# A change to a kernel

A Trainium2 kernel in raw Bass. Each change is traced through the code before it is run; then its result is given, and at the end why.

## The inputs

The reference program's inputs, by name, type and shape:

~~~text
x: float32 [1, 16, 2048, 2048]
L0_conv_qw1: float32 [1, 2048, 1, 2, 16]
L0_conv_qw2: float32 [1, 2048, 1, 2, 16]
L0_conv_kw1: float32 [1, 2048, 1, 2, 16]
L0_conv_kw2: float32 [1, 2048, 1, 2, 16]
L0_conv_qdd: float32 [1, 2048, 1, 16]
L0_conv_kdd: float32 [1, 2048, 1, 16]
L0_conv_w: float32 [1, 16, 16]
L1_conv_qw1: float32 [1, 2048, 1, 2, 16]
L1_conv_qw2: float32 [1, 2048, 1, 2, 16]
L1_conv_kw1: float32 [1, 2048, 1, 2, 16]
L1_conv_kw2: float32 [1, 2048, 1, 2, 16]
L1_conv_qdd: float32 [1, 2048, 1, 16]
L1_conv_kdd: float32 [1, 2048, 1, 16]
L1_conv_w: float32 [1, 16, 16]
L2_conv_w: float32 [1, 16, 16]
L2_conv_qw1: float32 [1, 2048, 1, 2, 16]
L2_conv_qw2: float32 [1, 2048, 1, 2, 16]
L2_conv_kw1: float32 [1, 2048, 1, 2, 16]
L2_conv_kw2: float32 [1, 2048, 1, 2, 16]
L2_conv_qdd: float32 [1, 2048, 1, 16]
L2_conv_kdd: float32 [1, 2048, 1, 16]
L3_conv_qw1: float32 [1, 2048, 1, 2, 16]
L3_conv_qw2: float32 [1, 2048, 1, 2, 16]
L3_conv_kw1: float32 [1, 2048, 1, 2, 16]
L3_conv_kw2: float32 [1, 2048, 1, 2, 16]
L3_conv_qdd: float32 [1, 2048, 1, 16]
L3_conv_kdd: float32 [1, 2048, 1, 16]
L3_conv_w: float32 [1, 16, 16]
~~~

## The kernel

This version passes the check below.

~~~python
from contextlib import ExitStack
import concourse.bass as bass
from concourse import mybir
F32 = mybir.dt.float32
ALU = mybir.AluOpType
ACT = mybir.ActivationFunctionType
P = 128
C = 16
L = 4
RANK = 2
T = S = 2048
G8 = P // C
TC = 256
SC = P
TG = TC // G8
SG = SC // G8
CHUNKS = T // TC
PAIRS = S // SC // 2
FREE = C * TC
BANK = 512
UNITS = FREE // BANK
AG = BANK // P
BG = BANK // TC
MIX_BANKS = 4
BX_BANKS = 2
TR_BANKS = 2
STAGE = 4
DMA = 16
HALF = 16
A_UNITS = L * TG // HALF
RAW = HALF * C * RANK
COEF = HALF * (RANK + 1)
KS = 2 * RANK * C + C
POOL_C = 12
HK_OPS = RANK * (C - 1)
K2_OPS = RANK * C - POOL_C - 1
V_SLOTS = 4
B_STEPS, A_STEPS = 4, 5
class Step:
    def __init__(self, it, k, ch, pr, first=False, last=False, chunk_end=False):
        self.it, self.k, self.ch, self.pr = it, k, ch, pr
        self.first, self.last, self.chunk_end = first, last, chunk_end
        self.has_m, self.has_e = not (last and k == 4), not first
        self.m_slot, self.e_slot = k % 2, (k + 1) % 2
        self.m_layer = 0 if k in (0, 1, 4) else 2
        self.e_layer = 1 if k in (1, 2) else 3
        self.parity = k % 2
        self.tr_extra = UNITS * {0: 0, 1: 0, 2: 1, 3: 3, 4: 5}[k]
    def count(self, per_step, extra=0):
        return self.it * (4 * per_step) + (per_step * self.k + extra)
    def transposed(self, extra=0):
        return self.it * (6 * UNITS) + (self.tr_extra + extra)
    def pairs(self, per_pair, extra=0):
        return self.it * per_pair + extra
def build_program(nc, x_t, x_s, q_second, q_coef, k_second, k_coef, k_scalars, w, shapes, out):
    with ExitStack() as ctx:
        def sb(name, cols):
            return ctx.enter_context(nc.sbuf_tensor(name, [P, cols], F32))
        def sem(name):
            return ctx.enter_context(nc.semaphore(name))
        by_t = [sb(f"by_t{x}", FREE) for x in "ab"]
        by_s = [sb(f"by_s{x}", FREE) for x in "ab"]
        pixels = [sb(f"pixels{x}", FREE) for x in "ab"]
        stage = sb("stage", STAGE * BANK)
        a_table = [sb(f"a_table{l}", TG * P) for l in range(L)]
        b_table = [sb(f"b_table{j}", SG * P) for j in range(2)]
        b_second = [sb(f"b_second{j}", RAW) for j in range(2)]
        b_coef = [sb(f"b_coef{j}", COEF) for j in range(2)]
        a_second = [sb(f"a_second{j}", RAW) for j in range(2)]
        a_coef = [sb(f"a_coef{j}", COEF) for j in range(2)]
        rank_terms = sb("rank_terms", RAW)
        diag_terms = sb("diag_terms", HALF * C)
        compact = sb("compact", HALF * C)
        hk = sb("hk", 2 * RANK * TC)
        v = sb("v", V_SLOTS * TC)
        kscal = [sb(f"kscal{j}", KS) for j in range(2)]
        w_eye = sb("w_eye", L * C)
        consts = sb("consts", P + 2 * G8 + 2 * C)
        ident = consts[:, 0:P]
        same_t = consts[:, P:P + G8]
        same_s = consts[:, P + G8:P + 2 * G8]
        eye_t = consts[:, P + 2 * G8:P + 2 * G8 + C]
        eye_s = consts[:, P + 2 * G8 + C:]
        mix_psum = [ctx.enter_context(nc.psum_tensor(f"mix_psum{i}", [P, BANK], F32)) for i in range(MIX_BANKS)]
        bx_psum = [ctx.enter_context(nc.psum_tensor(f"bx_psum{i}", [P, BANK], F32)) for i in range(BX_BANKS)]
        tr_psum = [ctx.enter_context(nc.psum_tensor(f"tr_psum{i}", [P, BANK], F32)) for i in range(TR_BANKS)]
        consts_in = sem("consts_in")
        by_t_in = [sem(f"by_t_in_{x}") for x in "ab"]
        by_s_in = [sem(f"by_s_in_{x}") for x in "ab"]
        by_s_moved = [sem(f"by_s_moved_{x}") for x in "ab"]
        bx_moved = [sem(f"bx_moved{j}") for j in range(STAGE)]
        stored = [sem(f"stored_{x}") for x in "ab"]
        b_raw_in = [sem(f"b_raw_in{j}") for j in range(2)]
        a_raw_in = [sem(f"a_raw_in{j}") for j in range(2)]
        kscal_in = [sem(f"kscal_in{j}") for j in range(2)]
        transposed = sem("transposed")
        bx_ready = sem("bx_ready")
        mixed = sem("mixed")
        by_t_copied = sem("by_t_copied")
        bx_staged = sem("bx_staged")
        hk_begun = sem("hk_begun")
        scaled = sem("scaled")
        v_ready = sem("v_ready")
        hk_added = sem("hk_added")
        added = sem("added")
        k2_added = sem("k2_added")
        v_added = sem("v_added")
        e_complete = sem("e_complete")
        w_eye_ready = sem("w_eye_ready")
        a_table_step = sem("a_table_step")
        b_table_step = sem("b_table_step")
        b_built = sem("b_built")
        a_built = sem("a_built")
        block = ctx.enter_context(nc.Block())
        def channel(slot, c):
            return pixels[slot][:, c * TC:(c + 1) * TC]
        def pixel_unit(slot, u):
            return pixels[slot][:, :].rearrange("s (q g) -> s q g", g=TG)[:, :, u * AG:(u + 1) * AG]
        def hk_of(step, i):
            j = step.parity * RANK + i
            return hk[:, j * TC:(j + 1) * TC]
        def k1(step, i, c):
            j = i * C + c
            return kscal[step.parity][:, j:j + 1]
        def k2(step, i, c):
            j = (RANK + i) * C + c
            return kscal[step.parity][:, j:j + 1]
        def kdd(step, c):
            return kscal[step.parity][:, 2 * RANK * C + c:2 * RANK * C + c + 1]
        def for_all_steps(eng, body, prologue):
            prologue()
            def pair(ch, pr, chunk_end=False, last=False):
                it = eng.snap(ch * PAIRS + pr) if not (isinstance(ch, int) and isinstance(pr, int)) else ch * PAIRS + pr
                for k in (1, 2, 3, 4):
                    body(Step(it, k, ch, pr, last=last, chunk_end=chunk_end))
            with eng.Fori(0, CHUNKS - 1) as ch:
                with eng.Fori(0, PAIRS - 1) as pr:
                    pair(ch, pr)
                pair(ch, PAIRS - 1, chunk_end=True)
            with eng.Fori(0, PAIRS - 1) as pr:
                pair(CHUNKS - 1, pr)
            pair(CHUNKS - 1, PAIRS - 1, last=True)
        step0 = Step(0, 0, 0, 0, first=True)
        @block.sync
        def _(sp):
            def load_by_t(slot, it):
                nc.sync.dma_start(by_t[slot][:, :], x_t[bass.ds(it * 2 + slot, 1)].rearrange("a p f -> (a p) f")
                                  ).then_inc(by_t_in[slot], DMA)
            def load_by_s(slot, it):
                nc.sync.dma_start(by_s[slot][:, :], x_s[bass.ds(it * 2 + slot, 1)].rearrange("a p f -> (a p) f")
                                  ).then_inc(by_s_in[slot], DMA)
            def load_b_raw(parity, half_layer, slot, pr):
                j = (pr * 2 + slot) * 2 + half_layer
                src = k_second[bass.ds(j, 1)].rearrange("a s f -> (a s) f").unsqueeze(1).to_broadcast([G8, C, RAW])
                nc.sync.dma_start(b_second[parity][:, :], src).then_inc(b_raw_in[parity], DMA)
                nc.sync.dma_start(b_coef[parity][:, :], k_coef[bass.ds(j, 1)].rearrange("a p f -> (a p) f")
                                  ).then_inc(b_raw_in[parity], DMA)
            def load_kscal(parity, half_layer, slot, pr):
                j = (pr * 2 + slot) * 2 + half_layer
                nc.sync.dma_start(kscal[parity][:, :], k_scalars[bass.ds(j, 1)].rearrange("a p f -> (a p) f")
                                  ).then_inc(kscal_in[parity], DMA)
            def move_bx(st):
                m = st.m_slot
                for u in range(UNITS):
                    sp.wait_ge(bx_staged, st.count(UNITS, u + 1))
                    for h in range(BG):
                        g = u * BG + h
                        src = stage[:, (u % STAGE) * BANK + h * TC:(u % STAGE) * BANK + (h + 1) * TC]
                        dst = pixels[m][g * G8:(g + 1) * G8, :].rearrange("s (c t) -> s c t", c=C)
                        nc.sync.dma_start(dst, src).then_inc(bx_moved[u % STAGE], DMA)
            def move_by_s(st):
                e = st.e_slot
                for g in range(SG):
                    src = pixels[e][g * G8:(g + 1) * G8, :].rearrange("s (c t) -> s c t", c=C)
                    nc.sync.dma_start(by_s[e][:, g * TC:(g + 1) * TC], src).then_inc(by_s_moved[e], DMA)
            def body(st):
                k = st.k
                nxt = 0 if st.chunk_end or st.last else st.pr + 1
                raw = {1: (1, 1, st.pr), 2: (0, 0, nxt), 3: (0, 1, nxt), 4: (1, 0, nxt)}[k]
                if k == 1 or (k <= 3 and not st.last):
                    sp.wait_ge(b_built, st.count(1, 1))
                    load_b_raw(st.parity, *raw)
                if not (st.last and k == 4):
                    src = {1: (0, 1, st.pr), 2: (1, 0, st.pr), 3: (1, 1, st.pr), 4: (0, 0, nxt)}[k]
                    sp.wait_ge(hk_added, st.count(HK_OPS, 1 - HK_OPS))
                    load_kscal(1 - st.parity, *src)
                if k == 3 and not st.last:
                    sp.wait_ge(bx_ready, st.count(UNITS))
                    load_by_s(0, st.it + 1)
                if k == 4 and not st.last:
                    sp.wait_ge(bx_ready, st.count(UNITS))
                    load_by_s(1, st.it + 1)
                    sp.wait_ge(stored[0], st.pairs(DMA, DMA))
                    load_by_t(0, st.it + 1)
                if st.has_m:
                    move_bx(st)
                sp.wait_ge(e_complete, st.count(1))
                e = st.e_slot
                if st.e_layer == 1:
                    move_by_s(st)
                else:
                    nc.sync.dma_start(out[bass.ds(st.it * 2 + e, 1)].rearrange("a p f -> (a p) f"),
                                      pixels[e][:, :]).then_inc(stored[e], DMA)
                if k == 4 and not st.last:
                    load_by_t(1, st.it + 1)
                if k == 4:
                    sp.wait_ge(stored[1], st.pairs(DMA, DMA))
                    if st.last:
                        sp.wait_ge(stored[0], st.pairs(DMA, DMA))
                    else:
                        load_b_raw(st.parity, *raw)
            def prologue():
                nc.sync.dma_start(consts[:, :], shapes).then_inc(consts_in, DMA)
                nc.sync.dma_start(w_eye[:, :], w.unsqueeze(1).to_broadcast([C, G8, L * C])).then_inc(consts_in, DMA)
                load_b_raw(0, 0, 0, 0)
                load_b_raw(1, 0, 1, 0)
                load_kscal(1, 0, 0, 0)
                load_by_s(0, 0)
                load_by_t(0, 0)
                load_by_s(1, 0)
                load_by_t(1, 0)
                sp.wait_ge(b_built, 1)
                load_b_raw(0, 1, 0, 0)
                move_bx(step0)
            for_all_steps(sp, body, prologue)
        @block.tensor
        def _(pe):
            def transposes(st, slot, first_unit):
                for u in range(UNITS):
                    pe.wait_ge(by_t_copied, st.transposed(first_unit + u + 1))
                    for g in range(AG):
                        src = pixel_unit(slot, u)[:, :, g]
                        last = nc.tensor.matmul(tr_psum[u % TR_BANKS][:, g * P:(g + 1) * P], src, ident,
                                                is_transpose=True, start=True, stop=True)
                    last.then_inc(transposed, 1)
            def b_products(st):
                m = st.m_slot
                if st.m_layer == 0:
                    pe.wait_ge(by_s_in[m], (st.pairs(DMA, DMA * (2 if st.k == 4 else 1))))
                else:
                    pe.wait_ge(by_s_moved[m], st.pairs(SG * DMA, SG * DMA))
                pe.wait_ge(b_built, st.count(1, 1))
                for u in range(UNITS):
                    if not (st.first and u < BX_BANKS):
                        pe.wait_ge(bx_staged, st.count(UNITS, u + 1 - BX_BANKS))
                    for h in range(BG):
                        g = u * BG + h
                        last = nc.tensor.matmul(bx_psum[u % BX_BANKS][:, h * TC:(h + 1) * TC],
                                                b_table[st.parity][:, g * P:(g + 1) * P],
                                                by_s[m][:, g * TC:(g + 1) * TC], start=True, stop=True)
                    last.then_inc(bx_ready, 1)
            def a_products(st, slot, layer, unit0, tr_units):
                for u in range(UNITS):
                    if tr_units is not None:
                        pe.wait_ge(by_t_copied, st.transposed(tr_units + u + 1 + TR_BANKS))
                    if not (st.first and u < MIX_BANKS):
                        pe.wait_ge(added, st.count(2 * UNITS, unit0 + u + 1 - MIX_BANKS))
                    for g in range(AG):
                        j = u * AG + g
                        last = nc.tensor.matmul(mix_psum[u % MIX_BANKS][:, g * P:(g + 1) * P],
                                                by_t[slot][:, j * P:(j + 1) * P],
                                                a_table[layer][:, j * P:(j + 1) * P], start=True, stop=True)
                    last.then_inc(mixed, 1)
            def wait_a_table(st, layer, next_chunk=False):
                pe.wait_ge(a_built, st.ch * A_UNITS + (A_UNITS * next_chunk + 2 * (layer + 1)))
            def body(st):
                pe.wait_ge(added, st.count(2 * UNITS, -UNITS))
                transposes(st, st.e_slot, 0)
                if st.m_layer == 2:
                    pe.wait_ge(e_complete, st.count(1, -1))
                    transposes(st, st.m_slot, UNITS)
                if st.has_m:
                    b_products(st)
                wait_a_table(st, st.e_layer)
                a_products(st, st.e_slot, st.e_layer, -UNITS, 0)
                if st.has_m:
                    wait_a_table(st, st.m_layer, next_chunk=st.chunk_end and st.k == 4)
                    if st.m_layer == 0:
                        pe.wait_ge(by_t_in[st.m_slot], st.pairs(DMA, DMA * (2 if st.k == 4 else 1)))
                    a_products(st, st.m_slot, st.m_layer, 0, UNITS if st.m_layer == 2 else None)
            def prologue():
                pe.wait_ge(consts_in, 2 * DMA)
                b_products(step0)
                wait_a_table(step0, 0)
                pe.wait_ge(by_t_in[0], DMA)
                a_products(step0, 0, 0, 0, None)
            for_all_steps(pe, body, prologue)
        @block.scalar
        def _(act):
            def copy_transposes(st, slot, first_unit, after=None):
                for u in range(UNITS):
                    act.wait_ge(transposed, st.transposed(first_unit + u + 1))
                    nc.scalar.activation(by_t[slot][:, u * BANK:(u + 1) * BANK], tr_psum[u % TR_BANKS][:, :],
                                         ACT.Copy).then_inc(by_t_copied, 1)
                    if after:
                        after(u)
            def stage_bx(st, after=None):
                for u in range(UNITS):
                    act.wait_ge(bx_ready, st.count(UNITS, u + 1))
                    if not (st.first and u < STAGE):
                        act.wait_ge(bx_moved[u % STAGE], st.count(2 * BG * DMA, (u // STAGE) * BG * DMA))
                    nc.scalar.activation(stage[:, (u % STAGE) * BANK:(u % STAGE + 1) * BANK], bx_psum[u % BX_BANKS][:, :],
                                         ACT.Copy).then_inc(bx_staged, 1)
                    if after:
                        after(u)
            def scale_by_kdd(st, c):
                if c:
                    act.wait_ge(hk_added, st.count(HK_OPS, RANK * c - HK_OPS))
                ch = channel(st.e_slot, c)
                nc.scalar.activation(ch, ch, ACT.Copy, scale=kdd(st, c)).then_inc(scaled, 1)
            def body(st):
                act.wait_ge(kscal_in[st.parity], st.pairs(2 * DMA, DMA * {1: 1, 2: 1, 3: 2, 4: 2}[st.k]))
                act.wait_ge(added, st.count(2 * UNITS, -UNITS))
                for i in range(RANK):
                    nc.scalar.activation(hk_of(st, i), channel(st.e_slot, 0), ACT.Copy,
                                         scale=k1(st, i, 0)).then_inc(hk_begun, 1)
                copy_transposes(st, st.e_slot, 0)
                pending = list(range(C))
                def some(n):
                    def run(u):
                        for _ in range(n):
                            if pending:
                                scale_by_kdd(st, pending.pop(0))
                    return run
                if st.m_layer == 2:
                    copy_transposes(st, st.m_slot, UNITS, some(1))
                if st.has_m:
                    stage_bx(st, some(1 if st.m_layer == 2 else 2))
                some(C)(0)
                for c in range(POOL_C):
                    if c == 0:
                        act.wait_ge(hk_added, st.count(HK_OPS))
                    act.wait_ge(v_added, st.count(POOL_C, c + 1 - POOL_C))
                    j = c % V_SLOTS
                    nc.scalar.activation(v[:, j * TC:(j + 1) * TC], hk_of(st, 1), ACT.Copy,
                                         scale=k2(st, 1, c)).then_inc(v_ready, 1)
            def prologue():
                act.sem_inc(by_t_copied, TR_BANKS)
                stage_bx(step0)
            for_all_steps(act, body, prologue)
        @block.vector
        def _(dve):
            def add_mixed(st, slot, unit0, u):
                dve.wait_ge(mixed, st.count(2 * UNITS, unit0 + u + 1))
                dst = pixel_unit(slot, u)
                src = mix_psum[u % MIX_BANKS][:, :].rearrange("s (g q) -> s q g", g=AG)
                nc.vector.tensor_tensor(dst, src, dst, ALU.add).then_inc(added, 1)
            def bx_in_pixels(st):
                for j in range(STAGE):
                    dve.wait_ge(bx_moved[j], st.count(2 * BG * DMA, 2 * BG * DMA))
            def body(st):
                e = st.e_slot
                dve.wait_ge(kscal_in[st.parity], st.pairs(2 * DMA, DMA * {1: 1, 2: 1, 3: 2, 4: 2}[st.k]))
                dve.wait_ge(added, st.count(2 * UNITS, -UNITS))
                for c in range(1, C):
                    for i in range(RANK):
                        j = RANK * (c - 1) + i
                        if c == 1:
                            dve.wait_ge(hk_begun, st.count(RANK, i + 1 - RANK))
                        else:
                            dve.wait_ge(hk_added, st.count(HK_OPS, j - 1 - HK_OPS))
                        nc.vector.scalar_tensor_tensor(out=hk_of(st, i), in0=channel(e, c), scalar=k1(st, i, c),
                                                       in1=hk_of(st, i), op0=ALU.mult, op1=ALU.add
                                                       ).then_inc(hk_added, 1)
                dve.wait_ge(scaled, st.count(C))
                for u in range(UNITS):
                    add_mixed(st, e, -UNITS, u)
                terms = [(c, 0) for c in range(C)] + [(c, 1) for c in range(POOL_C, C)]
                units = list(range(UNITS)) if st.has_m else []
                dve.wait_ge(hk_added, st.count(HK_OPS))
                dve.wait_ge(added, st.count(2 * UNITS))
                for n, (c, i) in enumerate(terms[:-1]):
                    if i == 1:
                        dve.wait_ge(k2_added, st.count(K2_OPS, c + 1 - K2_OPS))
                    nc.vector.scalar_tensor_tensor(out=channel(e, c), in0=hk_of(st, i), scalar=k2(st, i, c),
                                                   in1=channel(e, c), op0=ALU.mult, op1=ALU.add
                                                   ).then_inc(k2_added, 1)
                    if n % 2 and n >= 3 and units:
                        if units[0] == 0:
                            bx_in_pixels(st)
                        add_mixed(st, st.m_slot, 0, units.pop(0))
                for u in units:
                    add_mixed(st, st.m_slot, 0, u)
                dve.wait_ge(k2_added, st.count(K2_OPS))
                dve.wait_ge(v_added, st.count(POOL_C, V_SLOTS))
                c, i = terms[-1]
                nc.vector.scalar_tensor_tensor(out=channel(e, c), in0=hk_of(st, i), scalar=k2(st, i, c),
                                               in1=channel(e, c), op0=ALU.mult, op1=ALU.add).then_inc(e_complete, 1)
            def prologue():
                bx_in_pixels(step0)
                for u in range(UNITS):
                    add_mixed(step0, 0, 0, u)
            for_all_steps(dve, body, prologue)
        @block.gpsimd
        def _(pool):
            def build_compact(second, coef, eye, w, step, before):
                grid = compact[:, :].rearrange("p (g c) -> p g c", c=C)
                diag = diag_terms[:, :].rearrange("p (g c) -> p g c", c=C)
                terms = rank_terms[:, :].rearrange("p (g i c) -> p g i c", i=RANK, c=C)
                nc.gpsimd.tensor_tensor(
                    rank_terms[:, :].rearrange("p (g c) -> p g c", c=C),
                    second[:, :].rearrange("p (g c) -> p g c", c=C),
                    coef[:, 0:HALF * RANK].unsqueeze(2).to_broadcast([P, HALF * RANK, C]), ALU.mult).then_inc(step, 1)
                pool.wait_ge(step, before + 1)
                nc.gpsimd.tensor_tensor(grid, terms[:, :, 0, :], terms[:, :, 1, :], ALU.add).then_inc(step, 1)
                nc.gpsimd.tensor_tensor(
                    diag, eye.unsqueeze(1).to_broadcast([P, HALF, C]),
                    coef[:, HALF * RANK:].unsqueeze(2).to_broadcast([P, HALF, C]), ALU.mult).then_inc(step, 1)
                pool.wait_ge(step, before + 3)
                nc.gpsimd.tensor_tensor(grid, grid, diag, ALU.add).then_inc(step, 1)
                pool.wait_ge(step, before + 4)
                if w is not None:
                    nc.gpsimd.tensor_tensor(grid, grid, w.unsqueeze(1).to_broadcast([P, HALF, C]),
                                            ALU.add).then_inc(step, 1)
                    pool.wait_ge(step, before + 5)
                return grid
            def build_b_table(parity, before):
                grid = build_compact(b_second[parity], b_coef[parity], eye_s, None, b_table_step, before)
                nc.gpsimd.tensor_tensor(
                    b_table[parity][:, :].rearrange("p (g s c) -> p g s c", s=G8, c=C),
                    grid.unsqueeze(2).to_broadcast([P, HALF, G8, C]),
                    same_s.unsqueeze(1).unsqueeze(3).to_broadcast([P, HALF, G8, C]), ALU.mult).then_inc(b_built, 1)
            def build_a_half(layer, half, before):
                build_compact(a_second[half], a_coef[half], eye_t, w_eye[:, layer * C:(layer + 1) * C],
                              a_table_step, before)
                nc.gpsimd.tensor_tensor(
                    a_table[layer][:, half * HALF * P:(half + 1) * HALF * P].rearrange("p (g t) -> p g t", t=G8),
                    compact[:, :].unsqueeze(2).to_broadcast([P, HALF * C, G8]),
                    same_t.unsqueeze(1).to_broadcast([P, HALF * C, G8]), ALU.mult).then_inc(a_built, 1)
            def build_b(st):
                par = 1 - st.parity
                loads = {0: 1, 1: 2, 2: 2, 3: 3, 4: 3}[st.k]
                pool.wait_ge(b_raw_in[par], st.pairs(2 * 2 * DMA, loads * 2 * DMA))
                pool.wait_ge(b_built, st.count(1, 1))
                halves = {1: 0, 2: 0, 3: 2, 4: 4}[st.k] if st.chunk_end else 0
                if st.first:
                    pool.wait_ge(a_built, 2)
                else:
                    pool.wait_ge(a_built, st.ch * A_UNITS + (A_UNITS + halves))
                    pool.wait_ge(bx_ready, st.count(UNITS))
                build_b_table(par, st.count(B_STEPS, B_STEPS))
            def load_a_raw(ch, layer, half):
                j = (ch * L + layer) * 2 + half
                src = q_second[bass.ds(j, 1)].to_broadcast([C, G8, RAW])
                nc.gpsimd.dma_start(a_second[half][:, :], src).then_inc(a_raw_in[half], DMA)
                nc.gpsimd.dma_start(a_coef[half][:, :], q_coef[bass.ds(j, 1)].rearrange("a p f -> (a p) f")
                                    ).then_inc(a_raw_in[half], DMA)
            def build_a(ch, layer, b_tables, free=None):
                for half in range(2):
                    if not (isinstance(ch, int) and ch == 0 and layer == 0):
                        pool.wait_ge(a_built, ch * A_UNITS + (2 * layer + half - 1))
                    load_a_raw(ch, layer, half)
                pool.wait_ge(b_built, b_tables)
                if free is not None:
                    pool.wait_ge(*free)
                for half in range(2):
                    pool.wait_ge(a_raw_in[half], ch * (L * 2 * DMA) + (layer + 1) * 2 * DMA)
                    if half or layer or not (isinstance(ch, int) and ch == 0):
                        pool.wait_ge(a_built, ch * A_UNITS + (2 * layer + half))
                    build_a_half(layer, half, ch * (A_UNITS * A_STEPS) + (2 * layer + half) * A_STEPS)
            def add_v(st):
                for c in range(POOL_C):
                    pool.wait_ge(v_ready, st.count(POOL_C, c + 1 - POOL_C))
                    pool.wait_ge(k2_added, st.count(K2_OPS, c + 1 - K2_OPS))
                    ch = channel(st.e_slot, c)
                    j = c % V_SLOTS
                    term = nc.gpsimd.tensor_tensor(ch, ch, v[:, j * TC:(j + 1) * TC], ALU.add)
                    term.then_inc(v_added, 1)
            def body(st):
                if not (st.last and st.k >= 3):
                    build_b(st)
                add_v(st)
                if st.chunk_end and st.k >= 2:
                    layer = st.k - 2
                    build_a(st.ch + 1, layer, st.count(1, 2), (mixed, st.count(2 * UNITS, -UNITS)))
                    if layer == 2:
                        build_a(st.ch + 1, 3, st.count(1, 2), (mixed, st.count(2 * UNITS)))
            def prologue():
                pool.sem_inc(v_added, V_SLOTS)
                pool.wait_ge(consts_in, 2 * DMA)
                w_rows = w_eye[:, :].rearrange("p (l c) -> p l c", c=C)
                nc.gpsimd.tensor_tensor(w_rows, w_rows, eye_t.unsqueeze(1).to_broadcast([P, L, C]),
                                        ALU.add).then_inc(w_eye_ready, 1)
                pool.wait_ge(b_raw_in[0], 2 * DMA)
                build_b_table(0, 0)
                pool.wait_ge(w_eye_ready, 1)
                build_a(0, 0, 1)
                build_b(step0)
                for layer in (1, 2, 3):
                    build_a(0, layer, 2)
            for_all_steps(pool, body, prologue)
MATMUL_LAYERS, ELEMENT_LAYERS = (0, 2), (1, 3)
def kernel(**inputs):
    import numpy as np
    import concourse.bacc as bacc
    from concourse.bass_utils import run_bass_kernel_spmd
    def per_layer(name):
        return [np.asarray(inputs[f"L{l}_conv_{name}"]) for l in range(L)]
    stiles, halves = S // SC, TG // HALF
    x = np.asarray(inputs["x"]).reshape(C, T, S)
    x_t = x.reshape(C, CHUNKS, G8, TG, stiles, SC).transpose(1, 4, 0, 2, 3, 5).reshape(-1, P, FREE)
    x_s = x.reshape(C, CHUNKS, TC, stiles, SG, G8).transpose(1, 3, 5, 0, 4, 2).reshape(-1, P, FREE)
    q1 = np.stack([a.reshape(CHUNKS, G8, halves, HALF, RANK, C) for a in per_layer("qw1")], 1)
    q2 = np.stack([a.reshape(CHUNKS, G8, halves, HALF, RANK, C) for a in per_layer("qw2")], 1)
    qd = np.stack([a.reshape(CHUNKS, G8, halves, HALF, C) for a in per_layer("qdd")], 1)
    q_second = q2.transpose(0, 1, 3, 2, 4, 5, 6).reshape(-1, G8, RAW)
    q_coef = np.concatenate([q1.transpose(0, 1, 3, 6, 2, 4, 5).reshape(-1, P, HALF * RANK),
                             qd.transpose(0, 1, 3, 5, 2, 4).reshape(-1, P, HALF)], 2)
    k1, k2, kd = per_layer("kw1"), per_layer("kw2"), per_layer("kdd")
    m1 = np.stack([k1[l].reshape(stiles, SG, G8, RANK, C) for l in MATMUL_LAYERS], 1)
    m2 = np.stack([k2[l].reshape(stiles, SG, G8, RANK, C) for l in MATMUL_LAYERS], 1)
    md = np.stack([kd[l].reshape(stiles, SG, G8, C) for l in MATMUL_LAYERS], 1)
    k_second = m2.transpose(0, 1, 3, 2, 4, 5).reshape(-1, G8, RAW)
    k_coef = np.concatenate([m1.transpose(0, 1, 3, 5, 2, 4).reshape(-1, P, SG * RANK),
                             md.transpose(0, 1, 3, 4, 2).reshape(-1, P, SG)], 2)
    k_scalars = np.stack([np.concatenate([k1[l].reshape(stiles, SC, RANK * C), k2[l].reshape(stiles, SC, RANK * C),
                                          kd[l].reshape(stiles, SC, C)], 2) for l in ELEMENT_LAYERS], 1)
    k_scalars = k_scalars.reshape(-1, P, KS)
    w = np.stack([a.reshape(C, C) for a in per_layer("w")], 1).reshape(C, L * C)
    p = np.arange(P)[:, None]
    shapes = np.concatenate([p == np.arange(P), p % G8 == np.arange(G8), p // C == np.arange(G8),
                             p // G8 == np.arange(C), p % C == np.arange(C)], 1).astype(np.float32)
    nc = bacc.Bacc("TRN2", target_bir_lowering=False, num_devices=1)
    arrays, args = {}, []
    for name, a in (("x_t", x_t), ("x_s", x_s), ("q_second", q_second), ("q_coef", q_coef), ("k_second", k_second),
                    ("k_coef", k_coef), ("k_scalars", k_scalars), ("w", w), ("shapes", shapes)):
        arrays[name] = np.ascontiguousarray(a)
        args.append(nc.dram_tensor(name, a.shape, F32, kind="ExternalInput").ap())
    args.append(nc.dram_tensor("out", (CHUNKS * stiles, P, FREE), F32, kind="ExternalOutput").ap())
    build_program(nc, *args)
    result = run_bass_kernel_spmd(nc, [arrays], core_ids=[0]).results[0]["out"]
    return result.reshape(CHUNKS, stiles, SC, C, TC).transpose(3, 0, 4, 1, 2).reshape(1, C, T, S)
~~~

## The check

Each version is built for the chip and then run in the instruction-level simulator with its race detector on. The run must end, and the outputs must be finite and agree with the reference within bounds. A version can fail by a data race, a semaphore race, a deadlock, NaN or inf, wrong values, a read of memory that it has not written, or a refusal by the build. The simulator fills memory that was never written with NaN and refuses most reads of bytes that still belong to an earlier tile.

## Change 1, to the kernel above

~~~diff
--- before.py
+++ after.py
@@ -24,6 +24,7 @@
 MIX_BANKS = 4
 BX_BANKS = 2
 TR_BANKS = 2
+TR_LAG = 3
 STAGE = 4
 DMA = 16
 HALF = 16
@@ -32,8 +33,9 @@
 COEF = HALF * (RANK + 1)
 KS = 2 * RANK * C + C
 POOL_C = 12
-HK_OPS = RANK * (C - 1)
+HK_OPS = RANK * C
 K2_OPS = RANK * C - POOL_C - 1
+EARLY, FM0, FM2, EVERY, SC0, SC2, SCB, SCB2, BM0, BM2, BFIRST, AHEAD = 1, 6, 10, 3, 6, 3, 2, 2, 8, 5, 0, 2
 V_SLOTS = 4
 B_STEPS, A_STEPS = 4, 5
 class Step:
@@ -45,7 +47,8 @@
         self.m_layer = 0 if k in (0, 1, 4) else 2
         self.e_layer = 1 if k in (1, 2) else 3
         self.parity = k % 2
-        self.tr_extra = UNITS * {0: 0, 1: 0, 2: 1, 3: 3, 4: 5}[k]
+        self.tr_extra = UNITS * {0: 0, 1: 1, 2: 2, 3: 4, 4: 6}[k]
+        self.tr_new = UNITS if self.m_layer == 2 else 0
     def count(self, per_step, extra=0):
         return self.it * (4 * per_step) + (per_step * self.k + extra)
     def transposed(self, extra=0):
@@ -87,7 +90,7 @@
         consts_in = sem("consts_in")
         by_t_in = [sem(f"by_t_in_{x}") for x in "ab"]
         by_s_in = [sem(f"by_s_in_{x}") for x in "ab"]
-        by_s_moved = [sem(f"by_s_moved_{x}") for x in "ab"]
+        by_s_moved = [[sem(f"by_s_moved_{x}{u}") for u in range(UNITS)] for x in "ab"]
         bx_moved = [sem(f"bx_moved{j}") for j in range(STAGE)]
         stored = [sem(f"stored_{x}") for x in "ab"]
         b_raw_in = [sem(f"b_raw_in{j}") for j in range(2)]
@@ -98,7 +101,6 @@
         mixed = sem("mixed")
         by_t_copied = sem("by_t_copied")
         bx_staged = sem("bx_staged")
-        hk_begun = sem("hk_begun")
         scaled = sem("scaled")
         v_ready = sem("v_ready")
         hk_added = sem("hk_added")
@@ -172,7 +174,7 @@
                 e = st.e_slot
                 for g in range(SG):
                     src = pixels[e][g * G8:(g + 1) * G8, :].rearrange("s (c t) -> s c t", c=C)
-                    nc.sync.dma_start(by_s[e][:, g * TC:(g + 1) * TC], src).then_inc(by_s_moved[e], DMA)
+                    nc.sync.dma_start(by_s[e][:, g * TC:(g + 1) * TC], src).then_inc(by_s_moved[e][g // BG], DMA)
             def body(st):
                 k = st.k
                 nxt = 0 if st.chunk_end or st.last else st.pr + 1
@@ -180,29 +182,27 @@
                 if k == 1 or (k <= 3 and not st.last):
                     sp.wait_ge(b_built, st.count(1, 1))
                     load_b_raw(st.parity, *raw)
-                if not (st.last and k == 4):
-                    src = {1: (0, 1, st.pr), 2: (1, 0, st.pr), 3: (1, 1, st.pr), 4: (0, 0, nxt)}[k]
+                src = {1: (0, 1, st.pr), 2: (1, 0, st.pr), 3: (1, 1, st.pr), 4: (0, 0, nxt)}[k]
+                if k < 4:
                     sp.wait_ge(hk_added, st.count(HK_OPS, 1 - HK_OPS))
                     load_kscal(1 - st.parity, *src)
-                if k == 3 and not st.last:
-                    sp.wait_ge(bx_ready, st.count(UNITS))
-                    load_by_s(0, st.it + 1)
-                if k == 4 and not st.last:
-                    sp.wait_ge(bx_ready, st.count(UNITS))
-                    load_by_s(1, st.it + 1)
+                elif not st.last:
                     sp.wait_ge(stored[0], st.pairs(DMA, DMA))
-                    load_by_t(0, st.it + 1)
+                    load_kscal(1 - st.parity, *src)
                 if st.has_m:
                     move_bx(st)
+                if k >= 3 and not st.last:
+                    e = st.e_slot
+                    sp.wait_ge(bx_ready, st.count(UNITS))
+                    load_by_s(e, st.it + 1)
+                    sp.wait_ge(mixed, st.count(2 * UNITS))
+                    load_by_t(e, st.it + 1)
                 sp.wait_ge(e_complete, st.count(1))
-                e = st.e_slot
                 if st.e_layer == 1:
                     move_by_s(st)
                 else:
-                    nc.sync.dma_start(out[bass.ds(st.it * 2 + e, 1)].rearrange("a p f -> (a p) f"),
-                                      pixels[e][:, :]).then_inc(stored[e], DMA)
-                if k == 4 and not st.last:
-                    load_by_t(1, st.it + 1)
+                    nc.sync.dma_start(out[bass.ds(st.it * 2 + st.e_slot, 1)].rearrange("a p f -> (a p) f"),
+                                      pixels[st.e_slot][:, :]).then_inc(stored[st.e_slot], DMA)
                 if k == 4:
                     sp.wait_ge(stored[1], st.pairs(DMA, DMA))
                     if st.last:
@@ -225,22 +225,23 @@
             for_all_steps(sp, body, prologue)
         @block.tensor
         def _(pe):
-            def transposes(st, slot, first_unit):
-                for u in range(UNITS):
-                    pe.wait_ge(by_t_copied, st.transposed(first_unit + u + 1))
-                    for g in range(AG):
-                        src = pixel_unit(slot, u)[:, :, g]
-                        last = nc.tensor.matmul(tr_psum[u % TR_BANKS][:, g * P:(g + 1) * P], src, ident,
-                                                is_transpose=True, start=True, stop=True)
-                    last.then_inc(transposed, 1)
-            def b_products(st):
-                m = st.m_slot
-                if st.m_layer == 0:
+            def transpose_unit(st, slot, first_unit, u):
+                pe.wait_ge(by_t_copied, st.transposed(first_unit + u + 1))
+                for g in range(AG):
+                    src = pixel_unit(slot, u)[:, :, g]
+                    last = nc.tensor.matmul(tr_psum[u % TR_BANKS][:, g * P:(g + 1) * P], src, ident,
+                                            is_transpose=True, start=True, stop=True)
+                last.then_inc(transposed, 1)
+            def b_products(st, before=None, between=None):
+                m, m_layer_2 = st.m_slot, st.m_layer == 2
+                if not m_layer_2:
                     pe.wait_ge(by_s_in[m], (st.pairs(DMA, DMA * (2 if st.k == 4 else 1))))
-                else:
-                    pe.wait_ge(by_s_moved[m], st.pairs(SG * DMA, SG * DMA))
                 pe.wait_ge(b_built, st.count(1, 1))
                 for u in range(UNITS):
+                    if before:
+                        before(u)
+                    if m_layer_2:
+                        pe.wait_ge(by_s_moved[m][u], st.pairs(BG * DMA, BG * DMA))
                     if not (st.first and u < BX_BANKS):
                         pe.wait_ge(bx_staged, st.count(UNITS, u + 1 - BX_BANKS))
                     for h in range(BG):
@@ -249,94 +250,114 @@
                                                 b_table[st.parity][:, g * P:(g + 1) * P],
                                                 by_s[m][:, g * TC:(g + 1) * TC], start=True, stop=True)
                     last.then_inc(bx_ready, 1)
-            def a_products(st, slot, layer, unit0, tr_units):
-                for u in range(UNITS):
-                    if tr_units is not None:
-                        pe.wait_ge(by_t_copied, st.transposed(tr_units + u + 1 + TR_BANKS))
-                    if not (st.first and u < MIX_BANKS):
-                        pe.wait_ge(added, st.count(2 * UNITS, unit0 + u + 1 - MIX_BANKS))
-                    for g in range(AG):
-                        j = u * AG + g
-                        last = nc.tensor.matmul(mix_psum[u % MIX_BANKS][:, g * P:(g + 1) * P],
-                                                by_t[slot][:, j * P:(j + 1) * P],
-                                                a_table[layer][:, j * P:(j + 1) * P], start=True, stop=True)
-                    last.then_inc(mixed, 1)
+                    if between:
+                        between(u)
+            def a_product_unit(st, slot, layer, unit0, tr_unit, u):
+                if tr_unit is not None:
+                    pe.wait_ge(by_t_copied, st.transposed(tr_unit + u + 1 + TR_BANKS))
+                if not (st.first and u < MIX_BANKS):
+                    pe.wait_ge(added, st.count(2 * UNITS, unit0 + u + 1 - MIX_BANKS))
+                for g in range(AG):
+                    j = u * AG + g
+                    last = nc.tensor.matmul(mix_psum[u % MIX_BANKS][:, g * P:(g + 1) * P],
+                                            by_t[slot][:, j * P:(j + 1) * P],
+                                            a_table[layer][:, j * P:(j + 1) * P], start=True, stop=True)
+                last.then_inc(mixed, 1)
             def wait_a_table(st, layer, next_chunk=False):
                 pe.wait_ge(a_built, st.ch * A_UNITS + (A_UNITS * next_chunk + 2 * (layer + 1)))
+            def m_products(st, tr_unit):
+                for u in range(UNITS + TR_LAG):
+                    if u < UNITS:
+                        a_product_unit(st, st.m_slot, st.m_layer, 0, tr_unit, u)
+                    if u >= TR_LAG:
+                        pe.wait_ge(added, st.count(2 * UNITS, u - TR_LAG + 1))
+                        transpose_unit(st, st.m_slot, st.tr_new, u - TR_LAG)
             def body(st):
-                pe.wait_ge(added, st.count(2 * UNITS, -UNITS))
-                transposes(st, st.e_slot, 0)
+                def e_products(units):
+                    for u in units:
+                        a_product_unit(st, st.e_slot, st.e_layer, -UNITS, -UNITS, u)
+                wait_a_table(st, st.e_layer)
+                e_products(range(MIX_BANKS))
+                rest = list(range(MIX_BANKS, UNITS))
+                def some_e_products(count):
+                    e_products([rest.pop(0) for _ in range(min(count, len(rest)))])
                 if st.m_layer == 2:
                     pe.wait_ge(e_complete, st.count(1, -1))
-                    transposes(st, st.m_slot, UNITS)
+                    for u in range(AHEAD):
+                        transpose_unit(st, st.m_slot, 0, u)
+                def transposes(u):
+                    if u + AHEAD < UNITS:
+                        transpose_unit(st, st.m_slot, 0, u + AHEAD)
                 if st.has_m:
-                    b_products(st)
-                wait_a_table(st, st.e_layer)
-                a_products(st, st.e_slot, st.e_layer, -UNITS, 0)
+                    b_products(st, transposes if st.m_layer == 2 else None,
+                               lambda u: some_e_products(1 if u >= (BM2 if st.m_layer == 2 else BM0) else 0))
+                some_e_products(UNITS)
                 if st.has_m:
                     wait_a_table(st, st.m_layer, next_chunk=st.chunk_end and st.k == 4)
                     if st.m_layer == 0:
                         pe.wait_ge(by_t_in[st.m_slot], st.pairs(DMA, DMA * (2 if st.k == 4 else 1)))
-                    a_products(st, st.m_slot, st.m_layer, 0, UNITS if st.m_layer == 2 else None)
+                    m_products(st, 0 if st.m_layer == 2 else None)
             def prologue():
                 pe.wait_ge(consts_in, 2 * DMA)
                 b_products(step0)
                 wait_a_table(step0, 0)
                 pe.wait_ge(by_t_in[0], DMA)
-                a_products(step0, 0, 0, 0, None)
+                m_products(step0, None)
             for_all_steps(pe, body, prologue)
         @block.scalar
         def _(act):
-            def copy_transposes(st, slot, first_unit, after=None):
-                for u in range(UNITS):
-                    act.wait_ge(transposed, st.transposed(first_unit + u + 1))
-                    nc.scalar.activation(by_t[slot][:, u * BANK:(u + 1) * BANK], tr_psum[u % TR_BANKS][:, :],
-                                         ACT.Copy).then_inc(by_t_copied, 1)
-                    if after:
-                        after(u)
-            def stage_bx(st, after=None):
-                for u in range(UNITS):
-                    act.wait_ge(bx_ready, st.count(UNITS, u + 1))
-                    if not (st.first and u < STAGE):
-                        act.wait_ge(bx_moved[u % STAGE], st.count(2 * BG * DMA, (u // STAGE) * BG * DMA))
-                    nc.scalar.activation(stage[:, (u % STAGE) * BANK:(u % STAGE + 1) * BANK], bx_psum[u % BX_BANKS][:, :],
-                                         ACT.Copy).then_inc(bx_staged, 1)
-                    if after:
-                        after(u)
+            def copy_transpose(st, slot, first_unit, u):
+                act.wait_ge(transposed, st.transposed(first_unit + u + 1))
+                nc.scalar.activation(by_t[slot][:, u * BANK:(u + 1) * BANK], tr_psum[u % TR_BANKS][:, :],
+                                     ACT.Copy).then_inc(by_t_copied, 1)
+            def stage_bx(st, u):
+                act.wait_ge(bx_ready, st.count(UNITS, u + 1))
+                if not (st.first and u < STAGE):
+                    act.wait_ge(bx_moved[u % STAGE], st.count(2 * BG * DMA, (u // STAGE) * BG * DMA))
+                nc.scalar.activation(stage[:, (u % STAGE) * BANK:(u % STAGE + 1) * BANK], bx_psum[u % BX_BANKS][:, :],
+                                     ACT.Copy).then_inc(bx_staged, 1)
             def scale_by_kdd(st, c):
-                if c:
-                    act.wait_ge(hk_added, st.count(HK_OPS, RANK * c - HK_OPS))
+                act.wait_ge(hk_added, st.count(HK_OPS, RANK * (c + 1) - HK_OPS))
                 ch = channel(st.e_slot, c)
                 nc.scalar.activation(ch, ch, ACT.Copy, scale=kdd(st, c)).then_inc(scaled, 1)
             def body(st):
                 act.wait_ge(kscal_in[st.parity], st.pairs(2 * DMA, DMA * {1: 1, 2: 1, 3: 2, 4: 2}[st.k]))
-                act.wait_ge(added, st.count(2 * UNITS, -UNITS))
-                for i in range(RANK):
-                    nc.scalar.activation(hk_of(st, i), channel(st.e_slot, 0), ACT.Copy,
-                                         scale=k1(st, i, 0)).then_inc(hk_begun, 1)
-                copy_transposes(st, st.e_slot, 0)
-                pending = list(range(C))
-                def some(n):
-                    def run(u):
-                        for _ in range(n):
-                            if pending:
-                                scale_by_kdd(st, pending.pop(0))
-                    return run
+                channels = list(range(C))
+                def scale_some(count):
+                    for _ in range(min(count, len(channels))):
+                        scale_by_kdd(st, channels.pop(0))
+                scale_some(SC2 if st.m_layer == 2 else SC0)
                 if st.m_layer == 2:
-                    copy_transposes(st, st.m_slot, UNITS, some(1))
+                    for u in range(AHEAD):
+                        copy_transpose(st, st.m_slot, 0, u)
+                        scale_some(1)
                 if st.has_m:
-                    stage_bx(st, some(1 if st.m_layer == 2 else 2))
-                some(C)(0)
-                for c in range(POOL_C):
-                    if c == 0:
-                        act.wait_ge(hk_added, st.count(HK_OPS))
-                    act.wait_ge(v_added, st.count(POOL_C, c + 1 - POOL_C))
-                    j = c % V_SLOTS
-                    nc.scalar.activation(v[:, j * TC:(j + 1) * TC], hk_of(st, 1), ACT.Copy,
-                                         scale=k2(st, 1, c)).then_inc(v_ready, 1)
+                    for u in range(UNITS):
+                        if st.m_layer == 2 and u + AHEAD < UNITS:
+                            copy_transpose(st, st.m_slot, 0, u + AHEAD)
+                        stage_bx(st, u)
+                        scale_some(SCB if st.m_layer == 0 else SCB2)
+                scale_some(C)
+                products = list(range(POOL_C))
+                def multiply_some(count):
+                    for _ in range(min(count, len(products))):
+                        c = products.pop(0)
+                        if c == 0:
+                            act.wait_ge(hk_added, st.count(HK_OPS))
+                        act.wait_ge(v_added, st.count(POOL_C, c + 1 - POOL_C))
+                        j = c % V_SLOTS
+                        nc.scalar.activation(v[:, j * TC:(j + 1) * TC], hk_of(st, 1), ACT.Copy,
+                                             scale=k2(st, 1, c)).then_inc(v_ready, 1)
+                multiply_some(POOL_C)
+                if st.has_m:
+                    for u in range(UNITS):
+                        copy_transpose(st, st.m_slot, st.tr_new, u)
             def prologue():
                 act.sem_inc(by_t_copied, TR_BANKS)
-                stage_bx(step0)
+                for u in range(UNITS):
+                    stage_bx(step0, u)
+                for u in range(UNITS):
+                    copy_transpose(step0, 0, 0, u)
             for_all_steps(act, body, prologue)
         @block.vector
         def _(dve):
@@ -352,40 +373,42 @@
                 e = st.e_slot
                 dve.wait_ge(kscal_in[st.parity], st.pairs(2 * DMA, DMA * {1: 1, 2: 1, 3: 2, 4: 2}[st.k]))
                 dve.wait_ge(added, st.count(2 * UNITS, -UNITS))
+                for i in range(RANK):
+                    nc.vector.tensor_scalar(out=hk_of(st, i), in0=channel(e, 0), scalar1=k1(st, i, 0), scalar2=None,
+                                            op0=ALU.mult).then_inc(hk_added, 1)
                 for c in range(1, C):
                     for i in range(RANK):
-                        j = RANK * (c - 1) + i
-                        if c == 1:
-                            dve.wait_ge(hk_begun, st.count(RANK, i + 1 - RANK))
-                        else:
-                            dve.wait_ge(hk_added, st.count(HK_OPS, j - 1 - HK_OPS))
+                        dve.wait_ge(hk_added, st.count(HK_OPS, RANK * (c - 1) + i + 1 - HK_OPS))
                         nc.vector.scalar_tensor_tensor(out=hk_of(st, i), in0=channel(e, c), scalar=k1(st, i, c),
                                                        in1=hk_of(st, i), op0=ALU.mult, op1=ALU.add
                                                        ).then_inc(hk_added, 1)
                 dve.wait_ge(scaled, st.count(C))
                 for u in range(UNITS):
                     add_mixed(st, e, -UNITS, u)
-                terms = [(c, 0) for c in range(C)] + [(c, 1) for c in range(POOL_C, C)]
-                units = list(range(UNITS)) if st.has_m else []
                 dve.wait_ge(hk_added, st.count(HK_OPS))
                 dve.wait_ge(added, st.count(2 * UNITS))
-                for n, (c, i) in enumerate(terms[:-1]):
-                    if i == 1:
-                        dve.wait_ge(k2_added, st.count(K2_OPS, c + 1 - K2_OPS))
-                    nc.vector.scalar_tensor_tensor(out=channel(e, c), in0=hk_of(st, i), scalar=k2(st, i, c),
-                                                   in1=channel(e, c), op0=ALU.mult, op1=ALU.add
-                                                   ).then_inc(k2_added, 1)
-                    if n % 2 and n >= 3 and units:
-                        if units[0] == 0:
-                            bx_in_pixels(st)
+                def add_term(c, i):
+                    return nc.vector.scalar_tensor_tensor(out=channel(e, c), in0=hk_of(st, i), scalar=k2(st, i, c),
+                                                          in1=channel(e, c), op0=ALU.mult, op1=ALU.add)
+                units = list(range(UNITS)) if st.has_m else []
+                def add_mixed_some(count):
+                    if units and len(units) == UNITS:
+                        bx_in_pixels(st)
+                    for _ in range(min(count, len(units))):
                         add_mixed(st, st.m_slot, 0, units.pop(0))
-                for u in units:
-                    add_mixed(st, st.m_slot, 0, u)
+                for c in range(C):
+                    add_term(c, 0).then_inc(k2_added, 1)
+                    first = FM2 if st.m_layer == 2 else FM0
+                    if c >= first and (c - first) % EVERY == 0:
+                        add_mixed_some(1)
+                for c in range(POOL_C, C - 1):
+                    dve.wait_ge(k2_added, st.count(K2_OPS, c + 1 - K2_OPS))
+                    add_term(c, 1).then_inc(k2_added, 1)
+                    add_mixed_some(EARLY)
                 dve.wait_ge(k2_added, st.count(K2_OPS))
                 dve.wait_ge(v_added, st.count(POOL_C, V_SLOTS))
-                c, i = terms[-1]
-                nc.vector.scalar_tensor_tensor(out=channel(e, c), in0=hk_of(st, i), scalar=k2(st, i, c),
-                                               in1=channel(e, c), op0=ALU.mult, op1=ALU.add).then_inc(e_complete, 1)
+                add_term(C - 1, 1).then_inc(e_complete, 1)
+                add_mixed_some(UNITS)
             def prologue():
                 bx_in_pixels(step0)
                 for u in range(UNITS):
@@ -467,9 +490,11 @@
                     term = nc.gpsimd.tensor_tensor(ch, ch, v[:, j * TC:(j + 1) * TC], ALU.add)
                     term.then_inc(v_added, 1)
             def body(st):
-                if not (st.last and st.k >= 3):
+                if not (st.last and st.k >= 3) and BFIRST:
                     build_b(st)
                 add_v(st)
+                if not (st.last and st.k >= 3) and not BFIRST:
+                    build_b(st)
                 if st.chunk_end and st.k >= 2:
                     layer = st.k - 2
                     build_a(st.ch + 1, layer, st.count(1, 2), (mixed, st.count(2 * UNITS, -UNITS)))
~~~

### Trace

1. Hunks in order.
- Constants: `TR_LAG = 3`, `HK_OPS` 30→32, and interleave knobs.
- `tr_extra` renumbered and `tr_new` added (`transposed`, `by_t_copied`).
- `by_s_moved` becomes one semaphore per slot and unit; `hk_begun` is removed.
- sync: kscal gate at k=4, earlier `load_by_s`/`load_by_t`.
- tensor: transposes split per unit and interleaved with B products; each m product is followed by transposes lagging by 3.
- scalar: copies, staging and scales interleaved; final copies moved to the step end.
- vector: hk starts with `tensor_scalar`; m adds rearranged.
- gpsimd: `add_v` runs before `build_b`.

2. Constants by hand: UNITS = 4096/512 = 8, AG = 4, BG = 2, SG = 16, K2_OPS = 19. Transpose ranges per pair: step 0 uses 0..7 (slot 0), k=1 uses 8..15 (slot 1), k=2 uses 16..23 then 24..31, k=3 uses 32..39 then 40..47, and k=4 uses 48..55, which is step 0 of the next pair (`it * 48`). The next k=1 starts at 56. The e products wait with -UNITS: at k=1, `8 - 8 + u + 3`, which is copy u plus the two initial increments. The counts agree.

3. Do the new end-of-step transposes read finished pixels? `pe.wait_ge(added, st.count(2 * UNITS, u - TR_LAG + 1))` precedes transpose unit u-3, and an m add is issued only after `bx_in_pixels`. The copy into `by_t[slot]` unit u follows the product that read it, because matmuls complete in program order and `transposed` comes later. The next step's in-place scaling runs on the scalar engine after it has consumed all eight transposes. This part is ordered.

4. hk chain. The two `tensor_scalar` operations give counts 1 and 2. For c=1, i=0 the wait is for 1, and for i=1 it is for 2. At c=15, i=1 it is 30, and the operation produces 32. `scale_by_kdd` waits for `RANK * (c + 1)`, so both readers of channel c are finished. `tensor_scalar` has one SBUF tensor and a [P,1] fp32 scalar on the same partitions, legal on VectorE.

5. Sync loads. At k=3, e=0: `bx_ready >= it*32 + 32` covers the k=2 B products that read `by_s[0]`. `mixed >= it*64 + 48` covers the layer 3 e products, the last readers of `by_t[0]`. At k=4 the same holds for slot 1. The kscal load at k=4 targets parity 1, last used at k=3; `stored[0]` follows `e_complete` of k=3, and that term waited for `v_added` and `k2_added`. Each is closed by those lines.

6. `by_s_moved[e][g // BG]` gets two DMAs, 32 per pair, and the wait is `st.pairs(BG * DMA, BG * DMA)`. Unit 0's wait therefore covers only g=0,1, i.e. pixel partitions 0..15. The later move of B result unit 0 writes exactly partitions 0..15, so this pair of DMAs is still ordered through PE, scalar and sync.

7. Can the engines block each other at k=1? DVE adds m units 0..3 at c=6, 9, 12, 15, and 4..6 among the last terms. PE issues products 0..5 before transpose 2 needs a copy. That copy follows the scalar engine's 12 multiplies, which need Pool's adds, which need k2 terms c=0..11; DVE passes those with m units 0 and 1 only. Then the copies flow and unit 6 is produced. At k=2 the e product 4 after B unit 5 needs all 16 scales. Scalar has done 3 + 2 + 2 per unit, reaching 16 after unit 5, whose transposes and B product PE has already issued. No cycle appears.

8. Pool order: `add_v` needs only the current step's v and k2 terms, and the table for step k+1 is not needed until the next step. `build_a` at a chunk end still follows `build_b`, so the `a_built` thresholds still count the earlier halves. Table order holds.

9. Now the interleaved transposes at k=2, m_slot = 0, m_layer = 2. Question: who overwrites `pixels[0]` while PE still reads it? The readers are `pixel_unit(slot, u)[:, :, g]`, which is all 128 partitions at columns q*32 + u*4 + g. The writer is `move_bx`: `dst = pixels[m][g * G8:(g + 1) * G8, :]`. For unit 0 that is partitions 0..7 and 8..15, with all 4096 columns. So B unit 0 overlaps every transpose unit, not only unit 0.

10. What orders them? The sync engine waits only for `bx_staged >= st.count(UNITS, u + 1)`. PE issues transposes 0 and 1, then `before(0)` gives transpose 2, then B product 0 with `bx_ready`. The scalar engine copies transposes 0, 1 and 2 and then runs `stage_bx(st, 0)`, which increments `bx_staged`. So the DMA into partitions 0..15 is ordered after transposes 0..2 only. Previously all eight were issued before any B product, and that order carried the protection.

11. Does another wait save transposes 3..7? Transpose 5 is in `before(3)` and needs `by_t_copied` to include copy 3. The scalar engine makes copy 3 at its u=1, after `stage_bx(st, 0)` in its queue. Transpose 7 needs copy 5, at u=3, after `stage_bx` of units 0, 1 and 2. Those late reads therefore come after the gate for the write has already been issued, and no line makes PE wait for `bx_moved` or makes sync wait for `transposed`. Sync's earlier gates at k=2 (`b_built` and the first hk operation) say nothing of these reads. A middle trip, B unit 3, writes partitions 48..63 after transposes 0..5, leaving 6 and 7. The last, unit 7, is safe.

12. Consequence: the transposed input of layer 2 can receive the B result instead of the old pixels. That would also give wrong values, but the unordered read and DMA write of `pixels[0]` in SBUF exist on every schedule. k=3 repeats this with slot 1.

13. Weighing: step 0 and k=1 have m_layer 0 and no such read, and no stall was found ahead of k=2. New operands are legal, and the counts match. The first fault to be met should be the race between PE transposes 3..7 and the `move_bx` DMAs at the first k=2. Wrong values rank behind it as a consequence. The forecast is a data race.

Verdict before the run: it fails with a data race (chance of passing: 4 in 100).

### Result

The version failed with a data race.

~~~text
RaceCondition: Single-core race (core 0)
WRITE(pixelsa) without proper synchronization with prior op READ(pixelsa) which is PE instruction #223, but this WRITE is only synchronized with PE instructions through #222. The current op is SDMA packets on HWDGE queue of SP (qSPDynamicHW) engines 0,1,2,3,4,5,6,7 (#67 on engine 0).
Prior Instruction I-1689 :  PE Matmult wait:S[by_t_copied]>=R[PE_tmp_1686] out=[dt.float32@tr_psum1_set:[[512, 128], [1, 128]]] in=[dt.float32@consts_set:[[176, 128], [1, 128]], dt.float32@pixelsa_set+12:[[4096, 128], [32, 128]]] start_tensor_calc=True stop_tensor_calc=True is_transpose=True tile_size=(128, 128) tile_position=(0, 0) 
Current Instruction I-232 :  SP DMACopy wait:S[bx_staged]>=R[SP_tmp_229] out=[dt.float32@pixelsa_set:[[4096, 8], [256, 16], [1, 256]]] in=[dt.float32@stage_set:[[2048, 128], [1, 1], [1, 256]]] queue=qSPDynamicHW mode=Copy oob_is_err=True cce_op=AluOpType.bypass single_packet=False ant_dge_precooked=False  update:S[bx_moved0]+=16
~~~

## Trying a fix

Step 10 found this. PE #223 reads pixelsa+12 into tr_psum1, hence transpose 3's first matmul; #222 ends transpose 2. The SP write of eight partitions waits for bx_staged alone. A repair must hold move_bx until all eight transposes finish; one wait there keeps the interleaving, slot 1 included.

~~~diff
--- before.py
+++ after.py
@@ -164,4 +164,6 @@
             def move_bx(st):
                 m = st.m_slot
+                if st.m_layer == 2:
+                    sp.wait_ge(transposed, st.transposed(UNITS))
                 for u in range(UNITS):
                     sp.wait_ge(bx_staged, st.count(UNITS, u + 1))
~~~

The thresholds are 24 at k=2 and 40 at k=3, plus 48 per pair, so every interleaved read precedes the moves. The new risk is a deadlock: `stage_bx` unit 4 needs a move. Transpose 7 needs only copy 5, made before `stage_bx` unit 3, and B unit 4 needs only three staged units, so `transposed` still reaches its count. A race hidden among the rearranged adds or loads remains possible. Chance of passing: 88 in 100.

The patched version passed the check.

The patched version passed, though it was not run on a chip. The added wait cures the fault at both k=2 and k=3; since `move_bx` unit 0 overlaps every transpose unit, waiting for all eight is no excess. It gives up moves during the old transposes, and with them staging of unit 4 ahead of transpose 7. The cause's "#222 ends transpose 2" is false: that transpose ends at 220, and #222 is B product 0's second matmul.

## Why change 1 failed

By the Trainium skill's architecture page, engines run independently and synchronize only through semaphores, so a read and an overwrite on separate queues need one between them. Before the change, PE issued all eight old transposes ahead of any B product, so the `bx_staged` wait covered them. The same transpose could read overwritten bytes on hardware, because the code has no ordering wait there; this was not run.

The trace in hindsight. The forecast was right, and by the real cause. Steps 9 to 11 decided it: full-column writes, a gate covering transposes 0 to 2 only, and no other wait.

Step 5 is false where it says "`bx_ready >= it*32 + 32`". With `extra=0`, `st.count(UNITS)` at k=3 is `it*32 + 24`, exactly the end of the k=2 B products, so its conclusion stands. Step 1 is false where it lists an earlier `load_by_s`: both `load_by_s` calls stood before `move_bx` and now stand after it, so only `load_by_t` moved earlier. The verdict does not rest on either.

The wrong values of step 12 are a consequence that no run shows. The message confirms the pair on `pixelsa` only. The k=3 repeat on slot 1 follows from the code; the patched version passed with the wait in both places, and neither was tested alone.

To carry over. When reads are split and interleaved with the work whose completion releases a DMA overwrite, check that the DMA's wait covers the last read of every overlapping byte, since the old issue order may have been the only protection.
